# A change to a kernel

A Trainium2 kernel in raw Bass. Each change is traced through the code before it is run; then its result is given, and at the end why.

## The inputs

The reference program's inputs, by name, type and shape:

~~~text
x: float32 [100000, 128]
src: int32 [50000]
dst: int32 [50000]
edge_attr_16: float32 [50000, 16]
edge_weight: float32 [50000]
L0_gnn_lin_w: float32 [3, 128, 128]
L0_gnn_edge_w1: float32 [3, 16, 128]
L0_gnn_edge_b1: float32 [3, 128]
L0_gnn_edge_w2: float32 [3, 128, 128]
L0_gnn_edge_b2: float32 [3, 128]
L0_gnn_bias: float32 [3, 128]
L0_gnn_ln_w: float32 [3, 128]
L0_gnn_ln_b: float32 [3, 128]
L1_gnn_W: float32 [128, 128]
~~~

## The kernel

This version passes the check below. Parts that the changes do not touch are left out, as marked.

~~~python
import concourse.bass as bass
from concourse import mybir
from contextlib import ExitStack
N = 100000
E = 50000
D = 128
DE = 16
LAYERS = 3
P = 128
GT = 4
GROUPS = -(-E // (P * GT))
ITERS = GROUPS // 2
TILES = GROUPS * GT
EP = TILES * P
GE = GT * P
DUMP = N + 1
ROWS_OUT = DUMP + GE
# ... lines 18 to 29 stand in the diff
        self.credit = 2 * per if credit is None else credit
    def done(self, n, k=None):
        return n * self.per + (self.credit + (self.per if k is None else k))
    def free(self, n):
        return n * self.per + (self.credit - self.per)
def gnn(nc, t):
# ... lines 36 to 38 left out
    with ctx:
        def sb(name, shape, dt=f32):
            return ctx.enter_context(nc.sbuf_tensor(name, shape, dt))
        def ps(name):
            return ctx.enter_context(nc.psum_tensor(name, [P, GE], f32))
        def sem(name):
            return ctx.enter_context(nc.semaphore(name))
# ... lines 46 to 63 left out
        deg_b = sb("deg_b", [P, TILES])
        dis_b = sb("dis_b", [P, TILES])
# ... lines 66 to 74 left out
        src_a = sb("src_a", [P, TILES], i32)
        dst_a = sb("dst_a", [P, TILES], i32)
# ... lines 77 to 80 left out
        tmp_a = tmp_b
        src_f = sb("src_f", [P, TILES])
        cols = sb("cols", [P, TILES * 4])
        cols_out = sb("cols_out", [P, TILES * 4])
        own = sb("own", [P, 2 * TILES])
        src_row_idx = sb("src_row_idx", [P, TILES], i32)
        x1_idx = sb("x1_idx", [P, TILES], i32)
        add_idx = sb("add_idx", [P, TILES], i32)
        earlier = sb("earlier", [P, TILES])
        before = sb("before", [P, GT * GE])
# ... lines 91 to 93 left out
        first_v = sb("first_v", [TQ, GT * D])
        attr_s = sb("attr_s", [P, EP // 8])
        root_s = sb("root_s", [P, EP // 8])
        y, ho, x1, v_in, zz = (root_s[:, k * 2 * GE:(k + 1) * 2 * GE] for k in range(5))
# ... lines 98 to 104 stand in the diff
        stage_idx3 = sb("stage_idx3", [P, 2 * GT], i32)
        stage_row = sb("stage_row", [P, 2 * 2 * GT])
        stage_cols = sb("stage_cols", [P, 2 * 4 * GT])
        gat = sb("gat", [P, 2 * GE])
        rows = sb("rows", [P, 2 * GE], i32)
        rows_src = sb("rows_src", [P, 2 * GE], i32)
        attr = sb("attr", [DE + 1, 2 * GE])
# ... lines 112 to 115 left out
        xd = sb("xd", [P, 2 * GE])
# ... lines 117 to 131 left out
        def dram(name, shape, dt=f32):
            return nc.dram_tensor(name, shape, dt, kind="Internal").ap()
        node_tab = dram("node_tab", (N, 2))
        attr_d = dram("attr_d", (DE + 1, EP))
        rank3_d = dram("rank3_d", (3, EP))
# ... lines 137 to 148 stand in the diff
        seam_flat = sem("seam_flat")
        seam_down = sem("seam_down")
        edge_ready = sem("edge_ready")
        edge_stored = sem("edge_stored")
# ... lines 153 to 159 left out
        own_in = [sem("own_in0"), sem("own_in1")]
        own_kept = Count(sem("own_kept"))
        x_in = [sem("x_in0"), sem("x_in1")]
        x_based = Count(sem("x_based"))
        base_out = [sem("base_out0"), sem("base_out1")]
        dup_rows = [sem("dup_rows0"), sem("dup_rows1")]
        dup_done = Count(sem("dup_done"))
        idx_ready = sem("idx_ready")
        staged = sem("staged")
        gathered = [sem("gathered0"), sem("gathered1")]
        xd_in = [sem("xd_in0"), sem("xd_in1")]
        x1_out = [sem("x1_out0"), sem("x1_out1")]
# ... lines 172 to 175 left out
        var_ready = sem("var_ready")
        root_ready = sem("root_ready")
# ... lines 178 to 181 left out
        normed = Count(sem("normed"))
# ... lines 183 to 198 left out
        x1_ready = Count(sem("x1_ready"))
# ... lines 200 to 205 left out
        added = sem("added")
# ... lines 207 to 211 left out
        c_ready = Count(sem("c_ready"))
        def G(l, i, q):
            return i * 2 + (GROUPS * l + q)
        def cut(buf, q, b, w=P):
            return buf[:, (q * GT + b) * w:(q * GT + b + 1) * w]
        def part(buf, q, w=GE):
            return buf[:, q * w:(q + 1) * w]
        def shift(i, q, d):
            if isinstance(i, int) and not 0 <= i * 2 + q + d < GROUPS:
                return None
            return i + (q + d) // 2, (q + d) % 2
# ... lines 223 to 231 left out
        def _(sp):
# ... lines 233 to 264 left out
            for l in range(2):
                sp.dma_start(h_tab[l][0:1, :], zeros[0:1, 0:D]).then_inc(stored[l], 16)
            sp.dma_start(v_tab[0:1, :], zeros[0:1, 0:D]).then_inc(v_zeroed, 16)
            sp.wait_ge(edge_ready, 1)
            for dst, src in ((rank3_d[0], goes_on_b), (rank3_d[1], bias_row_b), (rank3_d[2], b2_row_b),
                             (attr_d[DE], root_b), (dis_d, dis_b), (head_d, head_b)):
                sp.dma_start(dst.rearrange("(p c) -> p c", c=TILES), src[:, :]).then_inc(edge_stored, 16)
            sp.wait_ge(edge_stored, 16 * 6)
            for j in range(DE):
                sp.dma_start(root_s[j * 8:(j + 1) * 8, :],
                             attr_d[DE].rearrange("(c r) -> c r", c=8)).then_inc(attr_loaded, 16)
            sp.dma_start(dis_t[:, :].rearrange("t (j p) -> t j p", j=GT),
                         dis_d.rearrange("(j t p) -> t j p", j=GT, p=P)).then_inc(turned_loaded, 16)
            with nc.allow_non_contiguous_dma(reason="one head row for each tile"):
# ... lines 279 to 307 stand in the diff
            def load_attr(l, i, q):
                sp.wait_ge(R_done.sem, R_done.free(G(l, i, q)))
                sp.dma_start(part(attr, q), attr_d[:, bass.ds(i * (-2 * GE) + (GROUPS - 1 - q) * GE, GE)]
                             ).then_inc(attr_in[q], 16)
            def load_rows(l, i, q):
                at = i * (-2 * GE) + (GROUPS - 1 - q) * GE
                n = G(l, i, q)
                sp.wait_ge(eq_ready.sem, eq_ready.free(n))
                sp.dma_start(part(rows, q), t["dst_row"][0:1, bass.ds(at, GE)]
# ... lines 317 to 332 stand in the diff
                             first_v[:, j * D:(j + 1) * D]).then_inc(firsts_out, 16)
            sp.wait_ge(firsts_out, 16 * GT)
            with sp.Fori(0, ITERS) as i:
                for q in range(2):
                    n = i * 2 + q
                    at = n * GE
                    sp.wait_ge(eqs_ready.sem, eqs_ready.free(n))
                    sp.wait_ge(M_done.sem, M_done.free(n))
                    sp.dma_start(part(rows, q), t["dst_row"][0:1, bass.ds(at, GE)]
                                 .broadcast_to([P, GE])).then_inc(v_loaded[q], 16)
                    sp.dma_start(part(rows_src, q), t["src_row"][0:1, bass.ds(at, GE)]
                                 .broadcast_to([P, GE])).then_inc(v_loaded[q], 16)
# ... lines 345 to 348 left out
        def _(pool):
            steps = [0]
            def hold(s, value):
                if isinstance(value, int):
                    pool.wait_ge(s, value)
                    return
                r = pool.to_reg(value)
                pool.wait_ge(credits_, 1)
                pool.wait_ge(s, r)
            def peeled(body):
                body(0, True)
                with pool.Fori(1, ITERS) as i:
                    body(i, False)
# ... lines 362 to 367 left out
            node_bound = pool.to_reg(N - 1)
            tab_bound = pool.to_reg(EP)
            out_bound = pool.to_reg(ROWS_OUT - 1)
# ... lines 371 to 374 left out
            def fill_node_tab(i, first):
                for q in range(2):
# ... lines 377 to 379 left out
                    pool.tensor_copy(part(stage_row, q, 2 * GT),
                                     node_row_b[:, bass.ds((i * 2 + q) * (2 * GT), 2 * GT)]).then_inc(staged, 1)
                    hold(staged, i * 2 + (q + 1))
                    for b in range(GT):
                        pool.indirect_dma_start(
                            node_tab[:, :], bass.IndirectOffsetOnAxis(ap=cut(stage_idx, q, b, 1), axis=0),
                            cut(stage_row, q, b, 2), None, bounds_check=node_bound,
                            oob_is_err=False).then_inc(tab_free[q], 16)
# ... lines 388 to 476 stand in the diff
            pool.wait_ge(v_zeroed, 16)
            for j in range(GT):
                pool.indirect_dma_start(
                    first_v[:, j * D:(j + 1) * D], None, v_tab[:, :],
# ... lines 481 to 500 stand in the diff
            v = nc.vector
            chain = [0]
            def link(ins):
                chain[0] += 1
                ins.then_inc(dve_step, 1)
                dve.wait_ge(dve_step, chain[0])
            for c in (sum_var, sum_root, row_var, row_root, own_kept, x_based, dup_done, normed, g_ready, T_done, hT_ready, R_done, rT_ready,
# ... lines 508 to 538 left out
            v.engine_nop().then_inc(var_ready, 1)
            dve.wait_ge(root_ready, 1)
            link(v.reciprocal(dis_b[:, :], root_b[:, :]))
            v.tensor_tensor(goes_on_b[:, :], tail_b[:, :], tile1, ALU.is_gt)
            v.tensor_tensor(tmp_b[:, :], head_b[:, :], tile0, ALU.max)
            link(v.tensor_tensor(b2_row_b[:, :], tail_b[:, :], tile1, ALU.min))
            link(v.scalar_tensor_tensor(b2_row_b[:, :], b2_row_b[:, :], 1.0, tmp_b[:, :], ALU.add, ALU.subtract))
            v.tensor_tensor(b2_row_b[:, :], b2_row_b[:, :], root_b[:, :], ALU.mult)
            link(v.tensor_scalar(bias_row_b[:, :], goes_on_b[:, :], -1.0, 1.0, ALU.mult, ALU.add))
# ... lines 548 to 554 stand in the diff
            co = cols_out[:, :].rearrange("p (c k) -> p c k", k=4)
            v.tensor_copy(cc[:, :, 0], dst_a[:, :])
            v.tensor_copy(co[:, :, 0], dst_a[:, :])
            v.tensor_copy(co[:, :, 2], src_a[:, :])
            v.tensor_copy(src_f[:, :], src_a[:, :])
            v.tensor_copy(co[:, :, 3], ew_a[:, :])
            link(v.tensor_tensor(is_head_a[:, :], dst_a[:, :], dst_a_prev[:, :], ALU.not_equal))
            link(v.tensor_copy(co[:, :, 1], is_head_a[:, :]))
            v.memset(co[0:1, :, 1], 1.0)
            link(v.scalar_tensor_tensor(tmp_a[:, :], dst_a[:, :], -float(SKIP), is_head_a[:, :], ALU.add, ALU.mult))
            link(v.tensor_scalar(x1_idx[:, :], tmp_a[:, :], float(SKIP), None, ALU.add))
# ... lines 566 to 571 left out
            v.tensor_tensor(attr_s[:, :], attr_s[:, :], root_s[:, :], ALU.mult).then_inc(attr_scaled, 1)
            L2 = slice((LAYERS - 1) * D, LAYERS * D)
            link(v.bn_stats(stats[:, 0:6], last_bias[:, :]))
            link(v.bn_aggr(mv[:, 0:2], stats[:, 0:6]))
            v.engine_nop().then_inc(var_ready, 1)
            dve.wait_ge(root_ready, 2)
            link(v.reciprocal(sc[:, 0:1], sc[:, 2:3]))
# ... lines 579 to 600 stand in the diff
                    dve.wait_ge(dup_rows[q], i * 16 + 16)
                    dve.wait_ge(dup_done.sem, dup_done.done(n) - 1)
                    for b in range(GT):
                        ins = v.scalar_tensor_tensor(
                            junk[:, b * GE:(b + 1) * GE], part(rows_src, q), src_f[:, bass.ds(n * GT + b, 1)],
# ... lines 606 to 624 stand in the diff
                LW = slice(l * D, (l + 1) * D)
                K = (14, 8, 16)[l]
                turn = [None, 0, 0]
                def mark(ins):
                    if turn[0] is None:
                        chain[0] += 1
                        value = chain[0]
                    else:
                        turn[2] += 1
                        value = turn[0] * K + (chain[0] - turn[1] * K + turn[2])
# ... lines 635 to 638 left out
                def step(ins, alone=False):
                    after(mark(ins), alone)
                def settle(s, value, alone=True):
                    if alone and not isinstance(value, int):
                        value = dve.to_reg(value)
                        dve.wait_ge(credits_, 1)
                    dve.wait_ge(s, value)
# ... lines 646 to 649 left out
                def scalars(i, q, c):
                    return cols[:, bass.ds(i * (-8 * GT) + (GROUPS - 1 - q) * (4 * GT), 4 * GT)].rearrange(
                        "p (b k) -> p b k", k=4)[:, :, c]
                def col(buf, q, b, c, w):
                    at = (q * GT + b) * w + c
# ... lines 655 to 659 left out
                def row_vars(q, value):
                    after(value, alone=True)
                    r = part(rmv, q, 2 * GT).rearrange("p (b k) -> p b k", k=2)
                    for b in range(GT):
                        ins = v.bn_aggr(r[:, b, :], rstats[:, 6 * b:6 * b + 6])
                    ins.then_inc(row_var.sem, 1)
                def row_scales(q, at, done, extra):
                    r = part(rmv, q, 2 * GT).rearrange("p (b k) -> p b k", k=2)
                    s2 = part(rsc, q, 2 * GT).rearrange("p (b k) -> p b k", k=2)
# ... lines 669 to 675 stand in the diff
                    dve.wait_ge(g_ready.sem, g_ready.free(G(l, i, q)))
                    dve.wait_ge(gathered[q], i * (16 * GT) + 16 * GT)
                    return row_stats(gat, q)
                def columns(i, q):
                    return mark(v.tensor_copy(part(stage_cols, q, 4 * GT),
                                              cols[:, bass.ds(i * (-8 * GT) + (GROUPS - 1 - q) * (4 * GT), 4 * GT)]))
                def equal(i, q, bs):
                    n = G(l, i, q)
                    if bs[0] == GT - 1:
                        dve.wait_ge(rows_in[q], i * 16 + (16 * (ITERS * l + 1)))
                        dve.wait_ge(U_done.sem, U_done.free(n))
# ... lines 687 to 691 left out
                def join(i, q):
                    n = G(l, i, q)
                    dve.wait_ge(zr_ready.sem, zr_ready.done(G(l - 1, i, q)))
                    for b in reversed(range(GT)):
                        zb = z[:, b * P:(b + 1) * P]
                        ins = v.scalar_tensor_tensor(cut(z2, q, b), psH[:, b * P:(b + 1) * P],
                                                     col(stage_cols, q, b, 3, 4), zb, ALU.mult, ALU.add)
                    ins.then_inc(z_ready.sem, 1)
                def take(i, q, s):
                    b = GT - 1 - s
                    dve.wait_ge(U_done.sem, U_done.done(G(l, i, q), s + 1))
                    v.tensor_copy(carry[0:1, LW], sums(q, b, 1)).then_inc(carried.sem, 1)
                    v.bn_stats(stats[:, 6 * b:6 * b + 6], sums(q, b)).then_inc(stat_done.sem, 1)
                def sum_vars(i, q):
# ... lines 706 to 710 left out
                    dve.wait_ge(act_done.sem, act_done.free(n))
                    v.tensor_tensor(scs(q)[:, :, 0], mvs(q)[:, :, 1], scalars(i, q, 2), ALU.mult
                                    ).then_inc(sum_var.sem, 1)
                def scale1(i, q):
                    dve.wait_ge(sum_root.sem, sum_root.done(G(l, i, q)))
# ... lines 716 to 718 left out
                def scale3(i, q):
                    v.scalar_tensor_tensor(scs(q)[:, :, 1], mvs(q)[:, :, 0], -1.0, scs(q)[:, :, 0],
                                           ALU.mult, ALU.mult).then_inc(y_ready.sem, 1)
                def centred(i, q):
                    for b in range(GT):
                        ins = v.scalar_tensor_tensor(cut(y, q, b), sums(q, b), col(mv, q, b, 0, 2),
                                                     ln_w[:, LW], ALU.subtract, ALU.mult)
                    ins.then_inc(U_free.sem, 1)
                def affine(i, q):
                    dve.wait_ge(U_free.sem, U_free.done(i * 2 + q))
                    for b in range(GT):
                        ins = v.scalar_tensor_tensor(cut(y, q, b), cut(y, q, b), col(sc, q, b, 0, 2),
# ... lines 731 to 737 stand in the diff
                    this, before, nx, rows3 = (shift(i, q, d) for d in (0, -1, 1, 3))
                    rows3 = rows3 if first else None
                    if nx:
                        value = columns(*nx)
                    if before:
                        value = scale1(*before)
# ... lines 744 to 747 left out
                    if before:
                        value = scale2(*before)
# ... lines 750 to 774 left out
                    if last and before:
                        after(x_value, alone=True)
                        r_value = row_stats(x1, before[1])
                    if this:
# ... lines 779 to 785 stand in the diff
                def body(i, lo):
                    turn[:] = [i, lo, 0] if lo is not None else [None, 0, 0]
                    for q in range(2):
                        one(i, q)
                    if lo is not None:
# ... lines 791 to 796 stand in the diff
                    n = i * 2 + q
                    dve.wait_ge(m_ready.sem, m_ready.free(n))
                    v.tensor_copy(part(stage_cols, q, 4 * GT),
                                  cols_out[:, bass.ds(n * (4 * GT), 4 * GT)]).then_inc(dve_step, 1)
                    dve.wait_ge(dve_step, n + (start + 1))
                    dve.wait_ge(v_loaded[q], i * 48 + 48)
                    dve.wait_ge(C_done.sem, C_done.free(n))
# ... lines 804 to 811 left out
        def _(act):
            a = nc.scalar
            act.wait_ge(credits_, 1)
            act.wait_ge(pool_step, 1)
            act.wait_ge(var_ready, 1)
# ... lines 817 to 829 stand in the diff
            def second(buf, q, c):
                return part(buf, q, 2 * GT).rearrange("p (b k) -> p b k", k=2)[:, :, c]
            for l in range(LAYERS):
                first, last = l == 0, l == LAYERS - 1
                table = v_tab if last else h_tab[l]
                def norm_root(i, q):
                    act.wait_ge(row_var.sem, row_var.done(G(l, i, q)))
                    roots(row_root, rsc, second(rmv, q, 1), q)
                def norm(i, q):
                    act.wait_ge(normed.sem, normed.done(G(l, i, q)))
                    for b in range(GT):
                        c = (q * GT + b) * 2
# ... lines 842 to 847 stand in the diff
                        a.copy(part(hT, q), psT[:, :]).then_inc(hT_ready.sem, 1)
                    else:
                        a.activation(part(hT, q), psT[:, :], ACT.Relu, bias=ln_cols[:, LAYERS + l - 1:LAYERS + l],
                                     scale=ln_cols[:, l - 1:l]).then_inc(hT_ready.sem, 1)
                def mlp(i, q):
                    act.wait_ge(R_done.sem, R_done.done(G(l, i, q)))
                    a.activation(part(rT, q), psR[:, :], ACT.Relu).then_inc(rT_ready.sem, 1)
                def keep_z(i, q):
                    n = G(l, i, q)
                    act.wait_ge(Z_done.sem, Z_done.done(n))
                    if first:
                        act.wait_ge(U_done.sem, U_done.free(n))
                        a.copy(part(z2, q), psZ[:, :]).then_inc(z_ready.sem, 1)
                    else:
                        act.wait_ge(z_ready.sem, z_ready.done(n) - 1)
                        a.copy(z[:, :], psZ[:, :]).then_inc(zr_ready.sem, 1)
                def store(i, q):
                    act.wait_ge(act_done.sem, act_done.done(G(l, i, q)))
                    act.dma_start(
                        table[1:EP + 1, :].rearrange("(c p) d -> p c d", p=P)[
                            :, bass.ds(i * (-2 * GT) + (GROUPS - 1 - q) * GT, GT), :],
                        part(ho, q).rearrange("p (b d) -> p b d", b=GT)).then_inc(stored[q], 16)
                def sum_roots(i, q):
                    act.wait_ge(sum_var.sem, sum_var.done(G(l, i, q)))
                    roots(sum_root, sc, second(sc, q, 0), q)
                def keep_normed(i, q):
                    act.wait_ge(y_ready.sem, y_ready.done(G(l, i, q)))
                    act.wait_ge(stored[q], i * 16 + (16 + 16 * ITERS * l))
# ... lines 876 to 881 left out
                def x1_root(i, q):
                    act.wait_ge(row_var.sem, row_var.done(i * 2 + (GROUPS + q)))
                    roots(row_root, rsc, second(rmv, q, 1), q)
                def x1_norm(i, q):
                    act.wait_ge(x1_ready.sem, x1_ready.done(i * 2 + q))
                    act.wait_ge(T2_done.sem, T2_done.free(i * 2 + q))
# ... lines 888 to 892 left out
                def turned_x1(i, q):
                    act.wait_ge(T2_done.sem, T2_done.done(i * 2 + q))
                    a.copy(zT[:, :], psT[:, :]).then_inc(zT_ready.sem, 1)
                def keep_v(i, q):
                    act.wait_ge(V_done.sem, V_done.done(i * 2 + q))
                    act.wait_ge(stored[q], i * 16 + (16 + 16 * ITERS * l))
                    a.copy(part(ho, q), psR[:, :]).then_inc(act_done.sem, 1)
                    store(i, q)
                def one(i, q):
                    this, before, before2, nx, nx2, rows3 = (shift(i, q, d) for d in (0, -1, -2, 1, 2, 3))
                    rows3 = rows3 if first else None
# ... lines 904 to 922 left out
                def body(i, lo):
                    for q in range(2):
                        one(i, q)
                bodies(act, body)
            for q in range(2):
                act.wait_ge(stored[q], 16 + 16 * ITERS * LAYERS)
            with act.Fori(0, ITERS) as i:
                for q in range(2):
                    n = i * 2 + q
                    act.wait_ge(M_done.sem, M_done.done(n))
                    for b in range(GT):
                        c = (q * GT + b) * 4 + 3
                        ins = a.activation(z[:, b * P:(b + 1) * P], psZ[:, b * P:(b + 1) * P], ACT.Copy,
# ... lines 936 to 942 stand in the diff
            T = nc.tensor
            pe.wait_ge(credits_, 1)
            pe.wait_ge(loaded, 16 * 24)
# ... lines 946 to 956 left out
            pe.wait_ge(idx_ready, 1)
            for l in range(LAYERS):
                first, last = l == 0, l == LAYERS - 1
                LW = slice(l * D, (l + 1) * D)
                def turn(i, q):
# ... lines 962 to 964 left out
                    else:
                        pe.wait_ge(gathered[q], i * (16 * GT) + (16 * GT * (ITERS * l + 1)))
# ... lines 967 to 970 left out
                def mlp(i, q):
# ... lines 972 to 977 left out
                    T.matmul(psR[:, :], edge_w1[:, LW], part(attr, q), start=True, stop=True).then_inc(R_done.sem, 1)
                def per_edge(i, q, bs):
                    n = G(l, i, q)
                    if bs[0] == GT - 1:
# ... lines 982 to 984 left out
                        if not first:
                            pe.wait_ge(zr_ready.sem, zr_ready.done(G(l - 1, i, q)) - 1)
# ... lines 987 to 993 left out
                def tile_sum(i, q, s):
                    n, b = G(l, i, q), GT - 1 - s
                    if s == 0:
                        pe.wait_ge(z_ready.sem, z_ready.done(n))
                        pe.wait_ge(eq_ready.sem, eq_ready.done(n))
                        pe.wait_ge(rank3_in[q], i * 16 + (16 * (ITERS * l + 1)))
                        if last:
                            pe.wait_ge(U_free.sem, U_free.free(i * 2 + q))
                        else:
                            pe.wait_ge(act_done.sem, act_done.free(n))
# ... lines 1004 to 1006 left out
                def tile_carry(i, q, s):
                    n, b = G(l, i, q), GT - 1 - s
                    value = carried.done(n, s)
                    value = value if isinstance(value, int) else pe.to_reg(value)
                    pe.wait_ge(credits_, 1)
                    pe.wait_ge(carried.sem, value)
# ... lines 1013 to 1019 left out
                def make_v(i, q):
                    pe.wait_ge(zT_ready.sem, zT_ready.done(i * 2 + q))
                    pe.wait_ge(act_done.sem, act_done.done(G(l, i, q)) - 1)
# ... lines 1023 to 1026 left out
                def one(i, q):
                    this, before2, nx, nx2 = (shift(i, q, d) for d in (0, -2, 1, 2))
# ... lines 1029 to 1056 left out
                def body(i, lo):
                    for q in range(2):
                        one(i, q)
# ... lines 1060 to 1092 left out
    prev, after = np.concatenate([none, dst_p[:-1]]), np.concatenate([dst_p[1:], none])
# ... lines 1094 to 1096 left out
    before = (c[None, None, :] < (c.reshape(GT, P).T)[:, :, None]).astype(np.float32).reshape(P, GT * GE)
# ... lines 1098 to 1120 left out
~~~

## The check

Each version is built for the chip and then run in the instruction-level simulator with its race detector on. The run must end, and the outputs must be finite and agree with the reference within bounds. A version can fail by a data race, a semaphore race, a deadlock, NaN or inf, wrong values, a read of memory that it has not written, or a refusal by the build. The simulator fills memory that was never written with NaN and refuses most reads of bytes that still belong to an earlier tile.

## Change 1, to the kernel above

~~~diff
--- before.py
+++ after.py
@@ -18,12 +18,12 @@
 SKIP = 2 * N
 LN_EPS = 1e-5
 FAR = 2.0 * EP
-RP, CR = 780, 13
-CHUNKS = RP // CR
-REST = N - P * RP
+XP, CHUNKS = 125, GROUPS + 2
+CR = N // (XP * CHUNKS)
+assert XP * CHUNKS * CR == N
 CW = CR * D
 TQ = TILES // GT
-STAGED_BEFORE = GROUPS * (2 + LAYERS + 1) + 1
+STAGED_BEFORE = GROUPS * (2 + LAYERS) + 1
 class Count:
     def __init__(self, sem, per=1, credit=None):
         self.sem, self.per = sem, per
@@ -98,7 +98,8 @@
         zT = root_s[:, 10 * GE:11 * GE]
         xin = sb("xin", [P, 2 * CW])
         xout = sb("xout", [P, 2 * CW])
-        hT, rT, z2 = (xin[:, k * 2 * GE:(k + 1) * 2 * GE] for k in range(3))
+        hT, rT = (xin[:, k * 2 * GE:(k + 1) * 2 * GE] for k in range(2))
+        z2 = sb("z2", [P, 2 * GE])
         base = sb("base", [P, D])
         stage_idx = sb("stage_idx", [P, 2 * GT], i32)
         stage_idx2 = sb("stage_idx2", [P, 2 * GT], i32)
@@ -137,12 +138,16 @@
         dis_d = dram("dis_d", (EP,))
         head_d = dram("head_d", (EP,))
         h_tab = [dram(f"h_tab{l}", (EP + 1, D)) for l in range(2)]
+        x_dst = dram("x_dst", [EP, D])
         v_tab = dram("v_tab", (EP + 1, D))
         out = t["out"]
         credits_ = sem("credits_")
         loaded = sem("loaded")
         zeroed = sem("zeroed")
         v_zeroed = sem("v_zeroed")
+        srcs_ready = sem("srcs_ready")
+        xd_stored = [sem("xd_stored0"), sem("xd_stored1")]
+        xd_loaded = [sem("xd_loaded0"), sem("xd_loaded1")]
         dve_step = sem("dve_step")
         pool_step = sem("pool_step")
         seam_up = sem("seam_up")
@@ -279,29 +284,29 @@
                 for j in range(GT):
                     sp.dma_start(first_head[:, j:j + 1],
                                  head_d.rearrange("(j t p) -> j t p", j=GT, p=P)[j, :, 0:1]).then_inc(turned_loaded, 16)
-            xv = t["x"][0:P * RP, :].rearrange("(p r) d -> p (r d)", p=P)
-            ov = out[0:P * RP, :].rearrange("(p r) d -> p (r d)", p=P)
-            with sp.Fori(0, CHUNKS // 2) as i:
+            xv = t["x"].rearrange("(p r) d -> p (r d)", p=XP)
+            ov = out[0:N, :].rearrange("(p r) d -> p (r d)", p=XP)
+            def load_x(c, q):
+                sp.dma_start(part(xin, q, CW)[0:XP, :], xv[:, bass.ds(c * CW, CW)]).then_inc(x_in[q], 16)
+            def store_based(c, q):
+                sp.dma_start(ov[:, bass.ds(c * CW, CW)], part(xout, q, CW)[0:XP, :]).then_inc(base_out[q], 16)
+            for q in range(2):
+                load_x(q, q)
+            with sp.Fori(0, ITERS) as i:
                 for q in range(2):
-                    sp.wait_ge(x_based.sem, x_based.free(i * 2 + q))
-                    sp.dma_start(part(xin, q, CW), xv[:, bass.ds((i * 2 + q) * CW, CW)]).then_inc(x_in[q], 16)
-                for q in range(2):
-                    sp.wait_ge(x_based.sem, x_based.done(i * 2 + q))
-                    sp.dma_start(ov[:, bass.ds((i * 2 + q) * CW, CW)], part(xout, q, CW)).then_inc(base_out[q], 16)
-            sp.wait_ge(x_based.sem, x_based.free(CHUNKS))
-            rest_in = xin[0:REST // 5, 0:5 * D]
-            sp.dma_start(rest_in, t["x"][P * RP:N, :].rearrange("(p r) d -> p (r d)", r=5)).then_inc(x_in[0], 16)
-            sp.wait_ge(x_based.sem, x_based.done(CHUNKS))
-            sp.dma_start(out[P * RP:N, :].rearrange("(p r) d -> p (r d)", r=5),
-                         xout[0:REST // 5, 0:5 * D]).then_inc(edge_stored, 16)
+                    n = i * 2 + q
+                    sp.wait_ge(x_based.sem, x_based.done(n))
+                    load_x(n + 2, q)
+                    store_based(n, q)
+                    sp.wait_ge(dup_done.sem, dup_done.free(n))
+                    sp.dma_start(part(rows_src, q), t["src_row"][0:1, bass.ds(n * GE, GE)]
+                                 .broadcast_to([P, GE])).then_inc(dup_rows[q], 16)
+            for q in range(2):
+                sp.wait_ge(x_based.sem, x_based.done(CHUNKS - 2 + q))
+                store_based(CHUNKS - 2 + q, q)
             sp.dma_start(out[DUMP:ROWS_OUT, :].rearrange("(p r) d -> p (r d)", p=P),
                          zeros[:, 0:GT * D]).then_inc(edge_stored, 16)
             sp.dma_start(out[N:N + 1, :], zeros[0:1, 0:D]).then_inc(edge_stored, 16)
-            with sp.Fori(0, ITERS) as i:
-                for q in range(2):
-                    sp.wait_ge(dup_done.sem, dup_done.free(i * 2 + q))
-                    sp.dma_start(part(rows_src, q), t["src_row"][0:1, bass.ds((i * 2 + q) * GE, GE)]
-                                 .broadcast_to([P, GE])).then_inc(dup_rows[q], 16)
             sp.wait_ge(attr_scaled, 1)
             sp.dma_start(attr_d[0:DE].rearrange("j (c r) -> (j c) r", c=8), attr_s[:, :]).then_inc(attr_stored, 16)
             sp.wait_ge(attr_stored, 16)
@@ -317,16 +322,40 @@
                              .broadcast_to([P, GE])).then_inc(rows_in[q], 16)
                 sp.wait_ge(U_done.sem, U_done.free(n))
                 sp.dma_start(part(rank3, q), rank3_d[:, bass.ds(at, GE)]).then_inc(rank3_in[q], 16)
+            def x_dst_rows(i, q):
+                return x_dst.rearrange("(c p) d -> p c d", p=P)[
+                    :, bass.ds(i * (-2 * GT) + (GROUPS - 1 - q) * GT, GT), :]
+            def move_x_dst(l, i, q):
+                xd_set = part(xd, q).rearrange("p (b d) -> p b d", b=GT)
+                if l == LAYERS - 2:
+                    sp.wait_ge(xd_in[q], i * (16 * GT) + 16 * GT)
+                    sp.dma_start(x_dst_rows(i, q), xd_set).then_inc(xd_stored[q], 16)
+                if l == LAYERS - 1:
+                    sp.wait_ge(x1_ready.sem, x1_ready.free(i * 2 + q))
+                    sp.dma_start(xd_set, x_dst_rows(i, q)).then_inc(xd_loaded[q], 16)
             for l in range(LAYERS):
+                if l == LAYERS - 1:
+                    for q in range(2):
+                        sp.wait_ge(xd_stored[q], 16 * ITERS)
                 load_attr(l, 0, 0)
-                with sp.Fori(0, ITERS - 1) as i:
+                load_attr(l, 0, 1)
+                load_rows(l, 0, 0)
+                load_attr(l, 1, 0)
+                load_rows(l, 0, 1)
+                move_x_dst(l, 0, 0)
+                with sp.Fori(1, ITERS - 1) as i:
                     load_attr(l, i, 1)
                     load_rows(l, i, 0)
+                    move_x_dst(l, i - 1, 1)
                     load_attr(l, i + 1, 0)
                     load_rows(l, i, 1)
+                    move_x_dst(l, i, 0)
                 load_attr(l, ITERS - 1, 1)
                 load_rows(l, ITERS - 1, 0)
+                move_x_dst(l, ITERS - 2, 1)
                 load_rows(l, ITERS - 1, 1)
+                move_x_dst(l, ITERS - 1, 0)
+                move_x_dst(l, ITERS - 1, 1)
             sp.wait_ge(firsts_in, 16 * GT)
             for j in range(GT):
                 sp.dma_start(v_tab[1:EP + 1, :].rearrange("(j t p) d -> j t p d", j=GT, p=P)[j, :, 0, :],
@@ -388,89 +417,89 @@
             peeled(fill_node_tab)
             for q in range(2):
                 pool.wait_ge(tab_free[q], 16 * GT * ITERS)
-            with pool.Fori(0, ITERS) as i:
-                for q in range(2):
-                    hold(own_kept.sem, own_kept.free(i * 2 + q))
-                    pool.tensor_copy(part(stage_idx, q, GT),
-                                     src_a[:, bass.ds((i * 2 + q) * GT, GT)]).then_inc(staged, 1)
-                    hold(staged, i * 2 + (2 * ITERS + q + 1))
-                    for b in range(GT):
-                        pool.indirect_dma_start(
-                            cut(stage_row, q, b, 2), None, node_tab[:, :],
-                            bass.IndirectOffsetOnAxis(ap=cut(stage_idx, q, b, 1), axis=0),
-                            bounds_check=node_bound, oob_is_err=False).then_inc(own_in[q], 16)
-            pool.wait_ge(own_kept.sem, own_kept.done(GROUPS - 1))
-            pool.wait_ge(idx_ready, 1)
-            steps[0] = 4 * ITERS
+            pool.tensor_copy(part(stage_idx2, 0, GT), src_a[:, (GROUPS - 1) * GT:GROUPS * GT]).then_inc(staged, 1)
+            hold(staged, 2 * ITERS + 1)
+            steps[0] = 2 * ITERS + 1
+            def fetch_own(q):
+                for b in range(GT):
+                    pool.indirect_dma_start(
+                        cut(stage_row, q, b, 2), None, node_tab[:, :],
+                        bass.IndirectOffsetOnAxis(ap=cut(stage_idx2, q, b, 1), axis=0),
+                        bounds_check=node_bound, oob_is_err=False).then_inc(own_in[q], 16)
+            fetch_own(0)
             for l in range(LAYERS):
                 last = l == LAYERS - 1
                 if l:
+                    pool.wait_ge(srcs_ready, 1)
                     for q in range(2):
                         pool.wait_ge(stored[q], 16 + 16 * ITERS * l)
                 if last:
                     for q in range(2):
                         pool.wait_ge(base_out[q], 16 * (CHUNKS // 2))
-                    pool.wait_ge(edge_stored, 16 * 9)
+                    pool.wait_ge(edge_stored, 16 * 8)
                 idx = src_a if l == 0 else src_row_idx
                 table, bound = (t["x"], node_bound) if l == 0 else (h_tab[l - 1], tab_bound)
+                def at(i, q):
+                    return bass.ds(i * (-2 * GT) + (GROUPS - 1 - q) * GT, GT)
                 def fetch(i, q, value):
-                    at = i * (-2 * GT) + (GROUPS - 1 - q) * GT
                     hold(T_done.sem, T_done.free(G(l, i, q)))
-                    pool.tensor_copy(part(stage_idx, q, GT), idx[:, bass.ds(at, GT)]).then_inc(staged, 1)
+                    nx = shift(i, q, 1)
+                    if l == 0 and nx:
+                        hold(own_kept.sem, own_kept.free(nx[0] * 2 + nx[1]))
+                        pool.tensor_copy(part(stage_idx2, nx[1], GT), src_a[:, at(*nx)])
+                    if l == LAYERS - 2:
+                        if shift(i, q, -2):
+                            hold(xd_stored[q], i * 16)
+                        pool.tensor_copy(part(stage_idx2, q, GT), dst_a[:, at(i, q)])
+                    pool.tensor_copy(part(stage_idx, q, GT), idx[:, at(i, q)]).then_inc(staged, 1)
                     hold(staged, value)
                     for b in reversed(range(GT)):
                         pool.indirect_dma_start(
                             cut(gat, q, b), None, table[:, :],
                             bass.IndirectOffsetOnAxis(ap=cut(stage_idx, q, b, 1), axis=0),
                             bounds_check=bound, oob_is_err=False).then_inc(gathered[q], 16)
-                def stage_sent(i, q):
-                    return pool.tensor_copy(part(stage_idx3, q, GT),
-                                            x1_idx[:, bass.ds(i * (-2 * GT) + (GROUPS - 1 - q) * GT, GT)])
-                def fetch_x(i, q, value):
-                    at = i * (-2 * GT) + (GROUPS - 1 - q) * GT
-                    if shift(i, q, -2):
-                        hold(x1_out[q], i * (16 * GT))
-                    sent = shift(i, q, -1)
-                    if sent:
-                        stage_sent(*sent)
-                    pool.tensor_copy(part(stage_idx2, q, GT), dst_a[:, bass.ds(at, GT)]).then_inc(staged, 1)
+                    if l == 0 and nx:
+                        fetch_own(nx[1])
+                    if l == LAYERS - 2:
+                        for b in range(GT):
+                            pool.indirect_dma_start(
+                                cut(xd, q, b), None, t["x"][:, :],
+                                bass.IndirectOffsetOnAxis(ap=cut(stage_idx2, q, b, 1), axis=0),
+                                bounds_check=node_bound, oob_is_err=False).then_inc(xd_in[q], 16)
+                def send_x1(i, q, value):
+                    hold(x1_ready.sem, x1_ready.done(i * 2 + q))
+                    pool.tensor_copy(part(stage_idx3, q, GT), x1_idx[:, at(i, q)]).then_inc(staged, 1)
                     hold(staged, value)
-                    for b in range(GT):
-                        pool.indirect_dma_start(
-                            cut(xd, q, b), None, t["x"][:, :],
-                            bass.IndirectOffsetOnAxis(ap=cut(stage_idx2, q, b, 1), axis=0),
-                            bounds_check=node_bound, oob_is_err=False).then_inc(xd_in[q], 16)
-                    if sent:
-                        send_x1(*sent)
-                def send_x1(i, q):
-                    hold(x1_ready.sem, x1_ready.done(i * 2 + q))
                     for b in range(GT):
                         pool.indirect_dma_start(
                             out[:, :], bass.IndirectOffsetOnAxis(ap=cut(stage_idx3, q, b, 1), axis=0),
                             cut(x1, q, b), None, bounds_check=node_bound,
                             oob_is_err=False).then_inc(x1_out[q], 16)
                 if not last:
-                    with pool.Fori(0, ITERS) as i:
+                    for q in range(2):
+                        fetch(0, q, steps[0] + q + 1)
+                    with pool.Fori(1, ITERS - 1) as i:
                         for q in range(2):
                             fetch(i, q, i * 2 + (steps[0] + q + 1))
-                    steps[0] += 2 * ITERS
+                    for q in range(2):
+                        fetch(ITERS - 1, q, steps[0] + GROUPS - 1 + q)
+                    steps[0] += GROUPS
                     continue
-                def body(i, value):
-                    for q in range(2):
-                        fetch(i, q, value + (2 * q + 1))
-                        fetch_x(i - 2, q, value + (2 * q + 2))
-                for n in range(4):
+                for n in range(5):
                     fetch(n // 2, n % 2, steps[0] + n + 1)
-                body(2, steps[0] + 4)
+                fetch(2, 1, steps[0] + 6)
+                send_x1(0, 0, steps[0] + 7)
+                steps[0] += 7
                 with pool.Fori(3, ITERS) as i:
-                    body(i, i * 4 + (steps[0] - 4))
-                steps[0] += 4 * ITERS - 4
-                for n in range(4):
-                    fetch_x(ITERS - 2 + n // 2, n % 2, steps[0] + n + 1)
-                steps[0] += 5
-                stage_sent(ITERS - 1, 1).then_inc(staged, 1)
-                hold(staged, steps[0])
-                send_x1(ITERS - 1, 1)
+                    value = i * 4 + (steps[0] - 12)
+                    fetch(i, 0, value + 1)
+                    send_x1(i - 3, 1, value + 2)
+                    fetch(i, 1, value + 3)
+                    send_x1(i - 2, 0, value + 4)
+                steps[0] += 4 * (ITERS - 3)
+                for n in range(GROUPS - 5, GROUPS):
+                    steps[0] += 1
+                    send_x1(n // 2, n % 2, steps[0])
             for q in range(2):
                 pool.wait_ge(stored[q], 16 + 16 * ITERS * LAYERS)
                 pool.wait_ge(x1_out[q], 16 * GT * ITERS)
@@ -481,20 +510,29 @@
                     bass.IndirectOffsetOnAxis(ap=first_idx[:, j:j + 1], axis=0),
                     bounds_check=tab_bound, oob_is_err=False).then_inc(firsts_in, 16)
             assert steps[0] == STAGED_BEFORE, steps[0]
-            def add_messages(i, first):
+            def stage_add(n, q):
+                pool.tensor_copy(part(stage_idx, q, GT), add_idx[:, bass.ds(n * GT, GT)]).then_inc(staged, 1)
+            def add_message(i, q, next_too=True):
+                n = i * 2 + q
+                hold(c_ready.sem, c_ready.done(n))
+                hold(staged, n + (STAGED_BEFORE + 1))
+                if not isinstance(n, int) or n:
+                    hold(added, n * (16 * GT))
+                for b in range(GT):
+                    pool.indirect_dma_start(
+                        out[:, :], bass.IndirectOffsetOnAxis(ap=cut(stage_idx, q, b, 1), axis=0),
+                        cut(ho, q, b), None, bounds_check=out_bound,
+                        oob_is_err=True, compute_op=ALU.add).then_inc(added, 16)
+                if next_too:
+                    stage_add(n + 1, 1 - q)
+            stage_add(0, 0)
+            for q in range(2):
+                add_message(0, q)
+            with pool.Fori(1, ITERS - 1) as i:
                 for q in range(2):
-                    n = i * 2 + q
-                    hold(c_ready.sem, c_ready.done(n))
-                    if q or not first:
-                        hold(added, n * (16 * GT))
-                    pool.tensor_copy(part(stage_idx, 0, GT), add_idx[:, bass.ds(n * GT, GT)]).then_inc(staged, 1)
-                    hold(staged, n + (steps[0] + 1))
-                    for b in range(GT):
-                        pool.indirect_dma_start(
-                            out[:, :], bass.IndirectOffsetOnAxis(ap=cut(stage_idx, 0, b, 1), axis=0),
-                            cut(ho, q, b), None, bounds_check=out_bound,
-                            oob_is_err=True, compute_op=ALU.add).then_inc(added, 16)
-            peeled(add_messages)
+                    add_message(i, q)
+            add_message(ITERS - 1, 0)
+            add_message(ITERS - 1, 1, False)
             pool.wait_ge(added, 16 * GT * GROUPS)
         @block.vector
         def _(dve):
@@ -548,7 +586,7 @@
             v.tensor_tensor(bias_row_b[:, :], bias_row_b[:, :], root_b[:, :], ALU.mult)
             row2 = node_row_b[:, :].rearrange("p (c k) -> p c k", k=2)
             v.tensor_copy(row2[:, :, 0], pos1)
-            v.tensor_copy(row2[:, :, 1], deg_b[:, :])
+            v.tensor_copy(row2[:, :, 1], dis_b[:, :])
             link(v.scalar_tensor_tensor(tmp_b[:, :], dst_b[:, :], -float(SKIP), is_head_b[:, :], ALU.add, ALU.mult))
             v.tensor_scalar(node_idx_b[:, :], tmp_b[:, :], float(SKIP), None, ALU.add).then_inc(edge_ready, 1)
             cc = cols[:, :].rearrange("p (c k) -> p c k", k=4)
@@ -579,22 +617,13 @@
             link(v.scalar_tensor_tensor(base[:, :], last_bias[:, :], mv[:, 0:1], ln_w[:, L2], ALU.subtract, ALU.mult))
             link(v.scalar_tensor_tensor(base[:, :], base[:, :], sc[:, 0:1], ln_b[:, L2], ALU.mult, ALU.add))
             link(v.tensor_scalar(base[:, :], base[:, :], 0.0, None, ALU.max))
-            def add_base(q, parts, n):
-                xi = xin[0:parts, q * CW:q * CW + n * D].rearrange("p (r d) -> p r d", d=D)
-                xo = xout[0:parts, q * CW:q * CW + n * D].rearrange("p (r d) -> p r d", d=D)
-                bb = base[0:parts, :].rearrange("p (o d) -> p o d", o=1).broadcast_to([parts, n, D])
-                return v.tensor_tensor(xo, xi, bb, ALU.add)
+            def add_base(q):
+                xi, xo = (part(buf, q, CW)[0:XP, :].rearrange("p (r d) -> p r d", d=D) for buf in (xin, xout))
+                bb = base[0:XP, :].rearrange("p (o d) -> p o d", o=1).broadcast_to([XP, CR, D])
+                v.tensor_tensor(xo, xi, bb, ALU.add).then_inc(x_based.sem, 1)
             for q in range(2):
                 dve.wait_ge(x_in[q], 16)
-                add_base(q, P, CR).then_inc(x_based.sem, 1)
-            with dve.Fori(1, CHUNKS // 2) as i:
-                for q in range(2):
-                    dve.wait_ge(x_in[q], i * 16 + 16)
-                    dve.wait_ge(base_out[q], i * 16)
-                    add_base(q, P, CR).then_inc(x_based.sem, 1)
-            dve.wait_ge(x_in[0], 16 * (CHUNKS // 2 + 1))
-            dve.wait_ge(base_out[0], 16 * (CHUNKS // 2))
-            add_base(0, REST // 5, 5).then_inc(x_based.sem, 1)
+                add_base(q)
             with dve.Fori(0, ITERS) as i:
                 for q in range(2):
                     n = i * 2 + q
@@ -606,19 +635,14 @@
                             before[:, b * GE:(b + 1) * GE], ALU.is_equal, ALU.mult,
                             accum_out=earlier[:, bass.ds(n * GT + b, 1)])
                     ins.then_inc(dup_done.sem, 1)
+                    dve.wait_ge(x_in[q], i * 16 + 32)
+                    dve.wait_ge(base_out[q], i * 16 + 16)
+                    add_base(q)
             dve.wait_ge(dup_done.sem, dup_done.done(GROUPS - 1))
             v.tensor_tensor(tmp_a[:, :], src_f[:, :], dump_a[:, :], ALU.subtract)
             link(v.tensor_scalar(earlier[:, :], earlier[:, :], 0.0, None, ALU.is_equal))
             link(v.tensor_tensor(tmp_a[:, :], tmp_a[:, :], earlier[:, :], ALU.mult))
             link(v.tensor_tensor(add_idx[:, :], tmp_a[:, :], dump_a[:, :], ALU.add))
-            dve.wait_ge(own_kept.sem, own_kept.done(GROUPS - 1))
-            ow = own[:, :].rearrange("p (c k) -> p c k", k=2)
-            v.tensor_copy(src_row_idx[:, :], ow[:, :, 0])
-            v.tensor_scalar(earlier[:, :], ow[:, :, 1], 0.0, None, ALU.is_gt)
-            v.tensor_scalar(tmp_a[:, :], ow[:, :, 1], 1e-30, None, ALU.max).then_inc(var_ready, 1)
-            dve.wait_ge(root_ready, 3)
-            link(v.reciprocal(tmp_a[:, :], tmp_a[:, :]))
-            link(v.tensor_tensor(cc[:, :, 3], tmp_a[:, :], earlier[:, :], ALU.mult))
             v.engine_nop().then_inc(idx_ready, 1)
             for l in range(LAYERS):
                 first, last = l == 0, l == LAYERS - 1
@@ -669,7 +693,9 @@
                     dve.wait_ge(row_root.sem, row_root.done(at))
                     step(v.reciprocal(s2[:, :, 0], s2[:, :, 0]))
                     if extra is not None:
-                        step(v.tensor_tensor(s2[:, :, 0], s2[:, :, 0], extra, ALU.mult))
+                        dve.wait_ge(own_in[q], extra)
+                        own_dis = part(stage_row, q, 2 * GT).rearrange("p (b k) -> p b k", k=2)[:, :, 1]
+                        step(v.tensor_tensor(s2[:, :, 0], s2[:, :, 0], own_dis, ALU.mult))
                     v.scalar_tensor_tensor(s2[:, :, 1], r[:, :, 0], -1.0, s2[:, :, 0],
                                            ALU.mult, ALU.mult).then_inc(done.sem, 1)
                 def norm_stats(i, q):
@@ -731,7 +757,9 @@
                                                      ln_b[:, LW], ALU.mult, ALU.add)
                     return mark(ins)
                 def make_x1(i, q):
-                    dve.wait_ge(xd_in[q], i * (16 * GT) + 16 * GT)
+                    dve.wait_ge(xd_loaded[q], i * 16 + 16)
+                    if shift(i, q, -2):
+                        dve.wait_ge(x1_out[q], i * (16 * GT))
                     dve.wait_ge(zz_ready.sem, zz_ready.free(i * 2 + q))
                     return mark(v.scalar_tensor_tensor(part(x1, q), part(y, q), 0.0, part(xd, q), ALU.max, ALU.add))
                 def one(i, q):
@@ -779,7 +807,7 @@
                         sum_vars(*this)
                     if rows3:
                         row_vars(rows3[1], r_value)
-                        row_scales(rows3[1], G(l, *rows3), normed, scalars(*rows3, 3))
+                        row_scales(rows3[1], G(l, *rows3), normed, rows3[0] * (16 * GT) + 16 * GT)
                     if last and before:
                         row_vars(before[1], r_value)
                         row_scales(before[1], before[0] * 2 + (GROUPS + before[1]), x1_ready, None)
@@ -791,6 +819,12 @@
                         assert turn[2] == K, (l, turn[2])
                         chain[0] += K * (ITERS - 3)
                 bodies(dve, body)
+                if first:
+                    dve.wait_ge(own_kept.sem, own_kept.done(GROUPS - 1))
+                    ow = own[:, :].rearrange("p (c k) -> p c k", k=2)
+                    link(v.tensor_copy(src_row_idx[:, :], ow[:, :, 0]))
+                    link(v.tensor_copy(cc[:, :, 3], ow[:, :, 1]))
+                    v.engine_nop().then_inc(srcs_ready, 1)
             start = chain[0]
             with dve.Fori(0, ITERS) as i:
                 for q in range(2):
@@ -817,13 +851,6 @@
             a.activation(root_b[:, :], deg_b[:, :], ACT.Sqrt).then_inc(root_ready, 1)
             act.wait_ge(var_ready, 2)
             a.activation(sc[:, 2:3], mv[:, 1:2], ACT.Sqrt, bias=eps[:, :]).then_inc(root_ready, 1)
-            with act.Fori(0, ITERS) as i:
-                for q in range(2):
-                    act.wait_ge(own_in[q], i * (16 * GT) + 16 * GT)
-                    a.copy(own[:, bass.ds((i * 2 + q) * (2 * GT), 2 * GT)],
-                           part(stage_row, q, 2 * GT)).then_inc(own_kept.sem, 1)
-            act.wait_ge(var_ready, 3)
-            a.activation(tmp_a[:, :], tmp_a[:, :], ACT.Sqrt).then_inc(root_ready, 1)
             def roots(done, to, var, q):
                 s = part(to, q, 2 * GT).rearrange("p (b k) -> p b k", k=2)[:, :, 0]
                 a.activation(s, var, ACT.Sqrt, bias=eps[:, :]).then_inc(done.sem, 1)
@@ -842,6 +869,9 @@
                         ins = a.activation(cut(gat, q, b), cut(gat, q, b), ACT.Relu,
                                            bias=rsc[:, c + 1:c + 2], scale=rsc[:, c:c + 1])
                     ins.then_inc(g_ready.sem, 1)
+                    act.wait_ge(own_in[q], i * (16 * GT) + 16 * GT)
+                    a.copy(own[:, bass.ds(i * (-4 * GT) + (GROUPS - 1 - q) * (2 * GT), 2 * GT)],
+                           part(stage_row, q, 2 * GT)).then_inc(own_kept.sem, 1)
                 def turned(i, q):
                     act.wait_ge(T_done.sem, T_done.done(G(l, i, q)))
                     if first:
@@ -936,7 +966,7 @@
                                            scale=stage_cols[:, c:c + 1])
                     ins.then_inc(m_ready.sem, 1)
                     act.wait_ge(C_done.sem, C_done.done(n))
-                    act.wait_ge(staged, n + STAGED_BEFORE)
+                    act.wait_ge(staged, n + (STAGED_BEFORE + 1))
                     a.copy(part(ho, q), psT[:, :]).then_inc(c_ready.sem, 1)
         @block.tensor
         def _(pe):
~~~

### Trace

**Step 1. The diff, in order.**
- Constants: XP=125, CHUNKS=100, CR=8, CW=1024. STAGED_BEFORE = 98*5+1 = 491.
- Buffers: `hT, rT` alias `xin`; `z2` gets its own tensor.
- New `x_dst`, `srcs_ready`, `xd_stored`, `xd_loaded`.
- SP: base loop merged with the `rows_src` loads; `move_x_dst` added to the layers; the remainder block is gone.
- Pool: own rows fetched inside layer 0, `xd` gathered in layer 1, `send_x1` reordered, adds staged one ahead.
- DVE: `row2[:, :, 1]` takes `dis_b`; base adds merged with the duplicate search; the writes of `src_row_idx` and `cc[:, :, 3]` move behind layer 0; `row_scales` reads `stage_row`; `make_x1` has new waits.
- ACT: the `own` copy moves into `norm`; the third root is gone; the `staged` wait is one higher.

**Step 2. Sizes.** 125*100*8 = 100000, so the assertion holds. `xin` has 2048 columns, and `hT` and `rT` take 1024 each. `xin`+`xout`+`z2` is 5120 columns against 6656 before, so space shrinks.

**Step 3. Do the base chunks keep order?** SP waits `x_based.done(n)` = n+3, which is two credits and n+1 adds, then overwrites input half q with chunk n+2 and stores chunk n. DVE adds chunk n+2 after `x_in[q] >= i*16+32` and `base_out[q] >= i*16+16`. At i=48 that is 800 and 784. Loads reach chunk 99, giving 50 on each semaphore. The tail waits `done(98)`=101 and `done(99)`=102. Pool needs 16*50 on `base_out`. Each half has one DMA in flight, since the next load follows an add that waited for the full count. `edge_stored` is 6+2=8, matching `16 * 8`.

**Step 4. Can the merged loop deadlock?** SP at n=2 needs add 2, which DVE does after duplicate 0. That needs `dup_rows[0]`, issued by SP at n=0. `dup_done.free(n)`=n+1 means n-2 is finished. It advances. The definition of `junk` is left out, so its bytes cannot be compared with `xout`.

**Step 5. `hT` over `xin`.** PE waits `idx_ready`, which DVE signals after the last add. ACT writes `hT` only after `T_done`. Ordered.

**Step 6. Counts of `staged`.** The fill gives 98 and the first own index 99. Layer 0 starts at 100, 101; i=1 gives 102, 103; i=47 ends at 195; the last pair is 196, 197. Layer 1 ends at 295. Layer 2 takes 296 to 302, then 46*4 more to 486, then five sends to 491. Sends 0, 1..92 and 93..97 cover all items. The assertion holds.

**Step 7. Own rows.** `fetch(n)` stages own n+1 after `own_kept.free(n+1)`, so own n-1 is kept. ACT keeps it after `normed`, which follows DVE's read of `own_dis`, so nothing overwrites `stage_row` too soon. Own 0 uses the last group, and `own` is written at `i * (-4 * GT) + (GROUPS - 1 - q) * (2 * GT)`, the same reversed order. DVE's `own_in` count for item k is (k//2)*64+64. The staging copy without an increment is followed on Pool by one with an increment, and each core takes instructions in order, so the wait on `staged` covers both.

**Step 8. `xd` through DRAM.** In layer 1 the gather for (i,q) waits `xd_stored[q] >= i*16`, SP stores after `xd_in[q] >= i*64+64`, and layer 2 waits 16*49 on both. Moves run 0, then 1..94 in the loop, then 95, 96, 97. In layer 2 the load waits for `x1_ready` of item m-2, behind DVE's read of that half. Does SP starve the pipeline? Move m follows row load m+1, which needs U of m-1; gather m+2 needs move m in layer 1. PE's `shift` looks at most two ahead, so this needs only the previous step. No cycle is visible, though PE's exact order is left out.

**Step 9. `x1` reuse.** `make_x1` waits `x1_out[q] >= i*64`, the send of the item two earlier. Pool issues that send (item m-2) after fetch m+3, which needs T of m+1. Both are available before DVE makes x1 of m.

**Step 10. The adds.** For n=0, `staged` is 492 = n+491+1. `stage_add(n+1)` comes after `added >= n*64`, so its half of `stage_idx` is free. ACT's `ho` write for n waits n+492, raised after adds up to n-2 landed. No cycle.

**Step 11. Who writes column 3 of `cols` now?** Before the change `link(v.tensor_tensor(cc[:, :, 3], tmp_a[:, :], earlier[:, :], ALU.mult))` ran before the layer loop. It is deleted. The new writer is `link(v.tensor_copy(cc[:, :, 3], ow[:, :, 1]))`, under `if first:` and after `bodies(dve, body)`, so after all of layer 0.

**Step 12. Who reads it before then?** `columns` copies `cols[:, bass.ds(..., 4 * GT)]` into `stage_cols`: sixteen consecutive floats per group, all four columns of each tile. `one` calls it under `if nx: value = columns(*nx)`, with no condition on the layer. The first call takes item 0, at columns 97*16 to 97*16+15 of `cols`; floats 3, 7, 11 and 15 are column 3. They were never written. Further reads follow for all 98 items of layer 0.

**Step 13. Does anything fill them?** The printed writers are `cc[:, :, 0]` and the late column 3; `co[:, :, 3]` belongs to `cols_out`. Lines 508 to 538 and 566 to 571 are left out; a fill there would have been redundant before, and the diff adds none. `join`, a printed user of column 3, waits with the index `G(l - 1, i, q)` and so does not serve layer 0. Layer 0's final numbers need not change, but the copy itself reads unwritten memory and carries NaN into `stage_cols`.

**Step 14. `dis_b`.** It is written under `link` before `row2` copies it; absent nodes keep zeros in the table. No guard of it for degree zero is printed.

**Step 15. Weighing.** Queue order, counts and buffer reuse close. The fault expected first is the layer 0 copy in `columns` of column 3 of `cols`, on every schedule, named best as a read of never-written memory, with NaN on the way as the near alternative. Doubt remains for an unseen initialisation or a simulator that lets a plain copy of such bytes go.

Verdict before the run: it reads memory that it has not written, or goes out of bounds (chance of passing: 34 in 100).

### Result

The version read memory that it had not written, or went out of bounds.

~~~text
RuntimeError: Attempt to read data for sbuf tensor cols (id: 41) accessed memory that's partially uninitialized
~~~

## Trying a fix

Steps 11 to 13 found it: the partially uninitialized `cols` of the message is column 3, read whole by `columns` in layer 0 before its moved writer. A repair needs finite bytes there earlier; one fill beside the column 0 copy serves every read.

~~~diff
--- before.py
+++ after.py
@@ -593,4 +593,5 @@
             co = cols_out[:, :].rearrange("p (c k) -> p c k", k=4)
             v.tensor_copy(cc[:, :, 0], dst_a[:, :])
+            v.memset(cc[:, :, 3], 0.0)
             v.tensor_copy(co[:, :, 0], dst_a[:, :])
             v.tensor_copy(co[:, :, 2], src_a[:, :])
~~~

The fill precedes many linked vector instructions, so layer 0's copies find it finished. It increments nothing, so `chain` and every count stay, and no space is added. The real values replace the zeros under `link` after layer 0, before `join` uses them. The remaining risk is a second fault in later layers or in the message adds, where some order rests on left-out lines; steps 8 to 10 make that less likely. Chance of passing: 82 in 100.

The patched version passed the check.

The pass confirms that the unwritten floats were column 3 and that the early fill orders and counts correctly; no chip ran it. "A repair needs finite bytes there earlier" is too strong: on the printed lines, leaving column 3 out of the copy in layer 0 should also do, though no run tried it. The fill defines the bytes read, but no printed line uses them before the real values arrive, so it mainly quiets the check. No part of the change is given up.

## Why change 1 failed

The rule is the stated check: a plain copy that reads memory that was never written fails, even where the copied value goes unused. Before the change, the write of `cc[:, :, 3]` ahead of `idx_ready` protected the same copy.

On the printed lines a chip would not be harmed: the copy would carry stale bits, and `row_scales` now takes its factor from `stage_row`. Some layer 0 code is left out.

The trace in hindsight. The forecast was right, and by the cause that the runs bear out. Steps 11 to 13 decided it.

"The first call takes item 0" in step 12 is a guess, because the code of `bodies` is left out; any layer 0 call suffices. Step 13 could not see the left-out lines. The failing run settles that they do not fill all of `cols`, and that the simulator does stop such a read, which closes both doubts of step 15. The run stopped at the read, so the NaN that step 13 has the copy carry never reached `stage_cols`. Step 8's "No cycle is visible" leaned on unseen PE order, step 9's "Both are available" on unseen PE and vector order, and step 14's "absent nodes keep zeros" on unseen setup. The pass of the patched version fits all three in the simulator, though none was tested alone.

To carry over. When a change moves the first write of some bytes, such as one interleaved column, to a later phase, check every read in the earlier phases that takes in those bytes, block copies included, even where nobody uses the copied values yet.
